# A change to a kernel

A Trainium2 kernel in raw Bass. Each change is traced through the code before it is run; then its result is given, and at the end why.

## The inputs

From the reference program:

~~~python
kernel_name = 'mk_adaln_attn_ffn_d2_seqx_r4_0cb072'
~~~

The reference program's inputs, by name, type and shape:

~~~text
x: float32 [8, 512, 256]
condB_tauraws: float32 [8]
cond_256: float32 [8, 64]
condB_bn2: float32 [8]
cond_1024: float32 [8, 256]
itok_B_0_7: int32 [8]
itok_B_0_6: int32 [8]
L0_cond_tau_ctx: float32 []
L0_cond_Wg: float32 [256, 512]
L0_cond_bg: float32 [256]
L0_cond_Wn1: float32 [64, 256]
L0_cond_bn1: float32 [64]
L0_cond_Wsoma: float32 [256, 256]
L0_cond_bsoma: float32 [256]
L0_cond_Wtemp: float32 [256, 256]
L0_cond_btemp: float32 [256]
L0_cond_Wout: float32 [256, 256]
L0_cond_gamma: float32 [256]
L0_cond_beta: float32 [256]
L0_attn_W_in: float32 [1024, 256]
L0_attn_conv_w: float32 [512, 1, 4]
L0_attn_conv_b: float32 [512]
L0_attn_W_x: float32 [96, 512]
L0_attn_W_dt: float32 [512, 64]
L0_attn_b_dt: float32 [512]
L0_attn_A_raw: float32 [16, 512]
L0_attn_D: float32 [512]
L0_attn_W_out: float32 [256, 512]
L0_cond2_weight: float32 [8, 256, 256]
L0_cond2_bias: float32 [8, 256]
L0_ffn_Wg: float32 [256, 8]
L0_ffn_bg: float32 [8]
L0_ffn_W1: float32 [8, 256, 512]
L0_ffn_b1: float32 [8, 512]
L0_ffn_W2: float32 [8, 512, 256]
L0_ffn_b2: float32 [8, 256]
L1_cond_wi: float32 [1024, 256]
L1_cond_wo: float32 [256, 1024]
L1_cond_common_wi_a: float32 [16, 256]
L1_cond_common_wi_b: float32 [1024, 16]
L1_cond_common_wo_a: float32 [16, 1024]
L1_cond_common_wo_b: float32 [256, 16]
L1_cond_experts_wi_a: float32 [8, 16, 256]
L1_cond_experts_wi_b: float32 [8, 1024, 16]
L1_cond_experts_wo_a: float32 [8, 16, 1024]
L1_cond_experts_wo_b: float32 [8, 256, 16]
L1_attn_Wq: float32 [512, 256]
L1_attn_Wk: float32 [512, 256]
L1_attn_Wv: float32 [2048, 256]
L1_cond2_down_w: float32 [8, 256, 128]
L1_cond2_down_b: float32 [8, 128]
L1_cond2_up_w: float32 [8, 128, 256]
L1_cond2_up_b: float32 [8, 256]
L1_cond2_ln_g: float32 [8, 256]
L1_cond2_ln_b: float32 [8, 256]
L1_ffn_Wg: float32 [256, 32]
L1_ffn_W1: float32 [32, 256, 128]
L1_ffn_W2: float32 [32, 128, 256]
L1_ffn_W3: float32 [32, 256, 128]
L1_ffn_Ws1: float32 [256, 256]
L1_ffn_Ws2: float32 [256, 256]
L1_ffn_Ws3: float32 [256, 256]
~~~

## The kernel

This version passes the check below. Parts that the changes do not touch are left out, as marked.

~~~python
from contextlib import ExitStack
import numpy as np
import concourse.bass as bass
from concourse import mybir
F32 = mybir.dt.float32
BF16 = mybir.dt.bfloat16
I32 = mybir.dt.int32
ALU = mybir.AluOpType
ACT = mybir.ActivationFunctionType
X = mybir.AxisListType.X
P = 128
B = 8
T = 512
TT = T // P
D = 256
# ... lines 16 to 27 left out
NH, RH = 8, 64
# ... lines 29 to 31 left out
N = B * T
CAP = 4 * (B * T * K1) // E1
# ... lines 34 to 36 left out
GR = 4
# ... lines 38 to 43 left out
        self.E, self.K = experts, chosen
# ... lines 45 to 52 left out
M1 = Mixture(E1, K1, CAP)
class Tensors:
    pass
class Chain:
    def __init__(self, eng, sem):
        self.eng, self.sem, self.n = eng, sem, 0
    def step(self, ins):
        ins.then_inc(self.sem, 1)
        self.n += 1
    def all_but(self, k):
        if self.n > k:
            self.eng.wait_ge(self.sem, self.n - k)
    def link(self, ins):
        self.step(ins)
        self.eng.wait_ge(self.sem, self.n)
def build(nc, a, out):
    with ExitStack() as ctx:
# ... lines 70 to 74 left out
        def sem(name, scope=ctx):
            s = scope.enter_context(nc.semaphore(name))
            sems.append(s)
            return s
# ... lines 79 to 89 left out
        tile_no = sb("tile_no", [P, -(-M1.tiles // P)])
# ... lines 91 to 98 left out
        tab_e = sb("tab_e", [1, M1.tiles], I32)
        tab_z = sb("tab_z", [1, M1.tiles], I32)
# ... lines 101 to 103 left out
        for M, n in ((M0, "0"), (M1, "1")):
            M.sorted = dram("sorted" + n, [M.places, ROW])
            M.slots = dram("slots" + n, [P * M.tiles + N * M.K + P * TT * M.K, D])
            M.pairs = M.slots[P * M.tiles:, :]
            M.weight = dram("weight" + n, [B + 1, P, TT * M.K])
        x1d = dram("x1d", [B, P, DC, T])
        modd = dram("modd", [NTR, T])
        bcd = dram("bcd", [2, 2 * NS, T])
        resd = dram("resd", [B, P, TT, D])
# ... lines 113 to 117 left out
        with ExitStack() as st:
            with nc.Block() as block:
                @block.gpsimd
                def _(pool):
                    pool.memset(zeros[:], 0.0).then_inc(masks, 1)
                    for t, v in ((epst, EPS), (ones, 1.0), (mean, 1.0 / D), (ident, 0.0), (tri, 1.0), (carry, 0.0)):
                        pool.memset(t[:], v).then_inc(masks, 1)
                    pool.wait_ge(masks, 7)
                    pool.affine_select(out=ident[:, :], in_=ident[:, :], compare_op=ALU.not_equal, fill=1.0,
                                       base=0, pattern=[[-1, P]], channel_multiplier=1).then_inc(masks, 1)
                    pool.affine_select(out=tri[:, :], in_=tri[:, :], compare_op=ALU.is_ge, fill=0.0,
                                       base=0, pattern=[[1, P]], channel_multiplier=-1).then_inc(masks, 1)
                    pairs = dict(pattern=[[K1, TT], [1, K1]], channel_multiplier=TT * K1)
                    small = dict(allow_small_or_imprecise_dtypes=True)
                    pool.iota(off[:, 0:E0], pattern=[[M0.region, E0]], base=-1, channel_multiplier=0, **small).then_inc(masks, 1)
                    pool.iota(off[:, E0:], pattern=[[M1.region, E1]], base=-1, channel_multiplier=0, **small).then_inc(masks, 1)
                    pool.iota(steps[:, :], pattern=[[P, N // P]], base=0, channel_multiplier=0, **small).then_inc(masks, 1)
                    pool.iota(tile_no[:, :], pattern=[[P, -(-M1.tiles // P)]], base=0, channel_multiplier=1, **small).then_inc(masks, 1)
                    pool.iota(own[:, :, :], base=0, **pairs, **small).then_inc(masks, 1)
                    number_slots(pool, M0).then_inc(masks, 1)
                @block.sync
                def _(sp):
                    sp.wait_ge(masks, 1)
                    for M in (M0, M1):
                        sp.dma_start(M.sorted[M.spare:M.spare + P, :], zeros[:, :]).then_inc(scratch, 16)
                    for q in range(TT * K0):
                        sp.dma_start(M0.pairs[N * K0 + P * q:N * K0 + P * (q + 1), :], zeros[:, 0:D]).then_inc(scratch, 16)
                    sp.dma_start(M0.weight[B], zeros[:, 0:TT * K0]).then_inc(scratch, 16)
                    sp.wait_ge(scratch, (3 + TT * K0) * 16)
        def load_first(st):
# ... lines 148 to 181 left out
            with nc.Block() as block:
                @block.sync
                def _(sp):
                    for t, name in loads:
                        sp.dma_start(t if isinstance(t, bass.AP) else t[:], a[name]).then_inc(ld, 16)
                    sp.dma_start(tau[:, 0:NTR], a["tau"].partition_broadcast(P)).then_inc(ld, 16)
                    sp.dma_start(tau[:, NTR:NTR + 1], a["tau_ctx"].partition_broadcast(P)).then_inc(ld, 16)
                    sp.dma_start(bn2[:, :], a["bn2"].rearrange("(d o) -> d o", o=1)).then_inc(ld, 16)
                    sp.dma_start(bg0[:, :], a["bg0"].partition_broadcast(P)).then_inc(ld, 16)
                    sp.wait_ge(ld, 16 * (len(loads) + 4))
                @block.scalar
                def _(act):
                    act.wait_ge(ld, 16 * (len(loads) + 4))
                    act.wait_ge(exps, 1)
                    act.activation(alpha[:, :], tau[:, :], ACT.Exp).then_inc(exps, 1)
                    act.activation(An[:, :, :], An[:, :, :], ACT.Exp).then_inc(exps, 1)
                    act.wait_ge(exps, 4)
                    act.activation(blend[:, :, :], blend[:, :, :], ACT.Exp).then_inc(exps, 1)
                @block.vector
                def _(dve):
# ... lines 202 to 204 left out
                    ch.step(dve.tensor_copy(ones_b[:, :], ones[:, :]))
                    ch.step(dve.tensor_copy(tri_b[:, :], tri[:, :]))
                    for j in range(JI):
                        for s in range(4):
                            ch.step(dve.tensor_scalar(Dc[:, j, s, :], ident[:, :], cw[:, j, s:s + 1], None, ALU.mult))
                        k = 5 * DC + 1 + 2 * JI + j
                        ch.step(dve.tensor_scalar(Dg[:, j, :], ident[:, :], vec[:, k:k + 1], None, ALU.mult))
# ... lines 212 to 227 left out
                    for j in range(DC):
                        for d in range(NTR):
                            ch.step(dve.tensor_scalar(mix[:, j, d, :], ident[:, :], blend[:, j, d:d + 1], None, ALU.mult))
            return (Wg, Wn1, Wn2, Wsoma, Wtemp, WoutC, Win, Wxd, Wxbc, Wdt, Wo, Wg0, bg0, vec, cw, An, alpha, bn2,
                    mix, Dg, Dc, h1, dts)
        def load_second(st):
# ... lines 234 to 245 left out
            with nc.Block() as block:
                @block.gpsimd
                def _(pool):
                    pool.memset(carry[:], 0.0).then_inc(clear, 1)
                    number_slots(pool, M1).then_inc(clear, 1)
                @block.sync
                def _(sp):
                    for t, name in ((wi, "wi"), (wo, "wo"), (Wg1, "Wg1"),
                                    (Wq, "Wq"), (Wk, "Wk"), (Wv, "Wv"), (Wsh, "Wsh")):
                        sp.dma_start(t if isinstance(t, bass.AP) else t[:], a[name]).then_inc(ld, 16)
            return wi, wo, Lr, Wg1, Wq, Wk, Wv, Wsh, ld
        for M, n in ((M0, "first"), (M1, "second")):
# ... lines 258 to 274 left out
        stage = ctx.enter_context(ExitStack())
# ... lines 276 to 304 left out
        def product(pe, dst, pairs, done=None):
            for i, (lhsT, rhs) in enumerate(pairs):
                last = pe.matmul(dst, lhsT, rhs, start=(i == 0), stop=(i == len(pairs) - 1))
            if done is not None:
                last.then_inc(done, 1)
        def choose(dve, ch, gate_exp, logits, probs, tmp, srt, small, E, K, k=0):
# ... lines 311 to 318 left out
            for t in range(TT):
                ch.step(dve.max(srt[:, t, :], probs[:, t, :]))
            ch.all_but(0)
# ... lines 322 to 325 left out
            for t in range(TT):
                ch.step(dve.tensor_tensor_scan(tmp[:, 2, t, :], tmp[:, 1, t, :], tmp[:, 1, t, :], 0.0,
                                               ALU.add, ALU.max))
            ch.all_but(0)
# ... lines 330 to 363 left out
        def route_tensors(M, st, R):
# ... lines 365 to 375 left out
            v.pw = sb("pw", [P, TT, K], scope=st)
# ... lines 377 to 389 left out
        def count_choices(pe, M, v, bank, k=0):
# ... lines 391 to 399 left out
        def select(dve, ch, M, v, bank, bias=None, k=0):
# ... lines 401 to 416 left out
        def place_pairs(dve, ch, M, v, bank, limit=False, k=0):
            E, K = M.E, M.K
            base = off[:, 0:E0] if M is M0 else off[:, E0:]
            pb, wgt, tmp, srt, small, pl, pw = v.pb, v.wgt, v.tmp, v.srt, v.small, v.pl, v.pw
# ... lines 421 to 424 left out
            ch.step(dve.tensor_tensor(carry[:, 0:E], carry[:, 0:E], ps[:, bank, TT * E:(TT + 1) * E], ALU.add))
# ... lines 426 to 433 left out
            for t in range(TT):
                ch.step(dve.max(srt[:, t, :], tmp[:, 1, t, :]))
            ch.all_but(0)
            ch.link(dve.tensor_scalar(pl[:, :, :], srt[:, :, 0:K], -1.0, float(M.none), ALU.mult, ALU.add))
            dve.tensor_copy(new_slot[:, :, :], slot[:, :, :]).then_inc(r_pl, 1)
            ch.link(dve.scalar_tensor_tensor(out=pw[:, :, :], in0=pl[:, :, :], scalar=float(M.none),
                                             in1=own[:, :, 0:K], op0=ALU.is_equal, op1=ALU.mult))
            dve.tensor_tensor(new_pl[:, :, 0:K], pl[:, :, :], pw[:, :, :], ALU.add).then_inc(r_pl, 1)
            dve.wait_ge(r_pl, (2 + K) * k + 1)
            ch.step(dve.tensor_scalar(slot[:, :, :], slot[:, :, :], float(T * K), None, ALU.add))
            for i in range(K):
# ... lines 445 to 447 left out
                dve.tensor_reduce(pw[:, :, i], tmp[:, 2], X, ALU.add).then_inc(r_pl, 1)
                dve.wait_ge(r_pl, (2 + K) * k + i + 3)
        def store_weights(sp, b, M, v, k=0):
            sp.wait_ge(r_pl, (2 + M.K) * (k + 1))
            sp.dma_start(M.weight[b], v.pw[:, :, :].rearrange("p t k -> p (t k)")).then_inc(r_out, 16)
        def second_tensors(st):
            v = route_tensors(M1, st, K1)
# ... lines 455 to 462 left out
        def second_pe(pe, v, part):
            if part == 0:
                route_logits(pe, M1, 7, ya, Wg1)
# ... lines 466 to 476 left out
            elif part == 4:
                pe.wait_ge(h_hh, ES)
                count_choices(pe, M1, v, 7)
# ... lines 480 to 499 left out
        def second_dve(dve, v):
            ch = Chain(dve, r_st)
            select(dve, ch, M1, v, 7)
            second_hidden(dve, v)
            place_pairs(dve, ch, M1, v, 7, limit=True)
# ... lines 505 to 515 left out
        def second_store(sp, b, v):
            store_weights(sp, b, M1, v)
            sp.wait_ge(h_acc, 2)
            sp.dma_start(resd[b], v.res[:, :, :]).then_inc(r_out, 16)
            sp.wait_ge(r_out, 32)
        def route_second_last(b, loads):
            with ExitStack() as st:
                v = second_tensors(st)
                m = table_tensors(M1, st)
                with nc.Block() as block:
                    @block.gpsimd
                    def _(pool):
                        send_rows(pool, M1, v)
                        pool.wait_ge(M1.listed, 16 * TT * K1 * (b + 1))
                    @block.tensor
                    def _(pe):
                        second_pe(pe, v, 0)
                        count_choices(pe, M1, v, 2)
                        second_pe(pe, v, 1)
                        turn_table(pe, m)
                        second_pe(pe, v, 2)
                        second_pe(pe, v, 3)
                        pe.wait_ge(h_hh, ES)
                        second_pe(pe, v, 5)
                    @block.scalar
                    def _(act):
                        second_act(act, v, 0)
                        second_act(act, v, 1)
                        pad_regions(act, M1, E1 // 2, E1 // 2)
                        second_act(act, v, 2)
                        second_act(act, v, 3)
                    @block.vector
                    def _(dve):
                        ch = Chain(dve, r_st)
                        select(dve, ch, M1, v, 7)
                        place_pairs(dve, ch, M1, v, 2, limit=True)
                        tile_table(dve, M1, m)
                        second_hidden(dve, v)
                        second_sum(dve, v)
                    @block.sync
                    def _(sp):
                        pad_regions(sp, M1, 0, E1 // 2)
                        second_store(sp, b, v)
                        sp.wait_ge(M1.padded, 16 * E1)
                        sp.wait_ge(M1.loaded, 16 * len(loads))
# ... lines 561 to 593 left out
        def route_dve(dve, n, v, ch, k=0):
# ... lines 595 to 622 left out
        def cond_pe(pe, n, c, k):
# ... lines 624 to 647 left out
            elif n in (3, 4, 5, 6):
                for d in (2 * (n - 3), 2 * (n - 3) + 1):
# ... lines 650 to 652 left out
                    for j in range(DC):
                        ins = pe.matmul(ps[:, 6 + j, :], mix[:, j, d, :], c.tr[:, d % 2, j, :],
                                        start=(d == 0), stop=(d == NTR - 1))
                    ins.then_inc(c_sum, 1)
# ... lines 657 to 699 left out
        def cond_dve(dve, n, c, ch, k):
# ... lines 701 to 705 left out
            elif n in (3, 4, 5, 6):
                if n == 3:
                    dve.wait_ge(c_wg, DC * (k + 1))
                    ch.step(dve.tensor_tensor(c.gated[:, :, :], x[:, :, :], c.wg[:, :, :], ALU.mult))
                for d in (2 * (n - 3), 2 * (n - 3) + 1):
                    dve.wait_ge(c_mb[d % 4], 32 * k + 16 * (d // 4 + 1))
                    ch.all_but(0)
# ... lines 713 to 719 left out
                    for j in range(DC):
                        ins = dve.tensor_tensor_scan(c.tr[:, d % 2, j, :], alpha[:, d:d + 1].to_broadcast([P, T]),
                                                     c.gm[:, j, :], 0.0, ALU.mult, ALU.add)
                        if j < DC - 1:
                            ch.step(ins)
                    ins.then_inc(c_tr, 1)
# ... lines 726 to 730 left out
            elif n == 8:
                dve.wait_ge(c_std, k + 1)
                ch.link(dve.reciprocal(c.rstd, c.std))
                for j in range(DC):
                    ch.step(dve.scalar_tensor_tensor(out=y[:, j, :], in0=c.oc[:, j, :], scalar=gamma[:, j:j + 1],
                                                     in1=c.rstd, op0=ALU.mult, op1=ALU.mult))
                for j in range(DC):
                    ch.all_but(0 if j else 1)
# ... lines 739 to 750 left out
        def ahead_pe(pe, n, m, k):
# ... lines 752 to 757 left out
            elif n in (9, 10):
                for j in (2 * (n - 9), 2 * (n - 9) + 1):
                    pe.wait_ge(m_tap, JI * k + j + 1)
                    for s in range(4):
                        ins = pe.matmul(ps[:, 4 + j, s:T], Dc[:, j, 3 - s, :], m.xs[:, j, 0:T - s],
                                        start=(s == 0), stop=(s == 3))
                    ins.then_inc(m_conv, 1)
# ... lines 765 to 882 left out
        def route_last(b, loads):
            M = M0
            with ExitStack() as st:
# ... lines 886 to 888 left out
                with nc.Block() as block:
                    @block.sync
                    def _(sp):
                        sp.dma_start(x1d[b], xm[:, :, :]).then_inc(r_out, 16)
                        load_experts(sp, M, loads)
                        sp.wait_ge(r_out, 32)
                        sp.wait_ge(M.padded, 16 * M.E)
                        sp.wait_ge(M.loaded, 16 * len(loads))
                    @block.gpsimd
                    def _(pool):
                        send_rows(pool, M, v)
                        pool.wait_ge(M.listed, 16 * TT * M.K * (b + 1))
                    @block.tensor
                    def _(pe):
                        for n in range(9):
                            route_pe(pe, n, v)
                        turn_table(pe, m)
                    @block.scalar
                    def _(act):
                        for n in range(9):
                            route_act(act, n, v)
                        pad_regions(act, M, 0, M.E)
                        store_weights(act, b, M, v)
                    @block.vector
                    def _(dve):
                        rt = Chain(dve, r_st)
                        for n in range(9):
                            route_dve(dve, n, v, rt)
                        rt.all_but(0)
                        tile_table(dve, M, m)
        def mixers(m):
            v, c = m.v, m.c
            last = NS * B
            def behind(b):
                return b - 1 if 1 <= b < B else None
            def next_up(b):
                return b + 1 if b + 1 < B else None
            with nc.Block() as block:
                @block.sync
                def _(sp):
# ... lines 929 to 952 left out
                    for b in range(B):
                        k, kc = behind(b), next_up(b)
                        for n in range(NS):
                            N = NS * b + n
# ... lines 957 to 964 left out
                            if n == 10 and b + 2 < B:
# ... lines 966 to 978 left out
                            sp.dma_start(M1.pairs[P * N:P * (N + 1), :], zeros[:, 0:D]).then_inc(z_slots, 16)
                            if n == 13 and kc is not None:
                                store_rows_bc(sp, c, kc)
                    load_subject(B - 1)
                    sp.wait_ge(f_w, 16 * B)
                    sp.wait_ge(z_slots, 16 * last)
                @block.gpsimd
                def _(pool):
                    pool.memset(m.dA[:, :, :, 0:1], 0.0).then_inc(s_cut, 1)
                    for k in range(B - 1):
                        send_rows_in_turn(pool, M0, v, k)
                        pool.wait_ge(M0.listed, 16 * TT * M0.K * (k + 1))
                @block.tensor
                def _(pe):
                    def add_state(N):
                        pe.wait_ge(s_pd, N + 1)
                        for j in range(JI):
                            ins = pe.matmul(ps[:, j, :], ident[:, :], m.hs[:, N % 3, j, :], start=False,
                                            stop=(N % NS == NS - 1))
                        ins.then_inc(s_acc, 1)
# ... lines 999 to 1014 left out
                    for b in range(B):
# ... lines 1016 to 1037 left out
                    pe.wait_ge(s_y, JI * B)
                    out_product()
                @block.scalar
                def _(act):
# ... lines 1042 to 1055 left out
                    for b in range(B):
# ... lines 1057 to 1072 left out
                def _(dve):
# ... lines 1074 to 1110 left out
                    for b in range(B):
                        k, kc = behind(b), next_up(b)
                        for n in range(NS):
                            N = NS * b + n
# ... lines 1115 to 1132 left out
                    gate(B - 1)
                    add_out(B - 1)
        def experts(M, wu, wd, biases=None):
# ... lines 1136 to 1138 left out
            with ExitStack() as st:
# ... lines 1140 to 1178 left out
                with nc.Block() as block:
                    @block.sync
                    def _(sp):
                        def load_rows(t, r, s, row):
                            reuse(sp, e_tx, t - 3)
                            reuse(sp, e_id, t - 3)
                            sp.dma_start(xg[:, s, :], M.sorted[bass.ds(row, P), :]).then_inc(M.gathered[s], 16)
                        pipeline(sp, 0, reader(sp, tab_z, M.spare), (0, load_rows))
                        for s in range(4):
                            sp.wait_ge(M.stored[s], 16 * (NT // 4))
                    @block.gpsimd
                    def _(pool):
                        def keep_slots(t):
                            pool.wait_ge(M.gathered[t % 4], 16 * (t // 4 + 1))
                            pool.tensor_scalar(idt[:, t:t + 1], xg[:, t % 4, D:D + 1], spare[:, t:t + 1], None, ALU.max).then_inc(e_id, 1)
                        def scatter(t):
                            pool.wait_ge(e_id, t + 1)
                            pool.wait_ge(e_od, t + 1)
                            pool.indirect_dma_start(M.slots, bass.IndirectOffsetOnAxis(idt[:, t:t + 1], 0),
                                                    og[:, t % 4, :], None).then_inc(M.stored[t % 4], 16)
                        pool.iota(spare[:, :], pattern=[[P, NT]], base=0, channel_multiplier=1,
                                  allow_small_or_imprecise_dtypes=True).then_inc(e_sp, 1)
                        pool.wait_ge(e_sp, 1)
                        for t in range(AHEAD):
                            keep_slots(t)
                        for t in range(NT):
                            scatter(t)
                            if t + AHEAD < NT:
                                keep_slots(t + AHEAD)
                    @block.tensor
                    def _(pe):
                        def turn_rows(t, r, s, _):
                            pe.wait_ge(M.gathered[s], r * 16 + 16)
                            reuse(pe, e_cx, t - 1)
                            for j in range(DC):
                                ins = pe.transpose(ps[:, s % 2, j * P:(j + 1) * P], xg[:, s, j * P:(j + 1) * P], ident[:, :])
                            ins.then_inc(e_tx, 1)
# ... lines 1216 to 1220 left out
                        def turn_hidden(t, r, s, _):
                            pe.wait_ge(e_hid, t + 1)
                            reuse(pe, e_ch, t - 1)
                            for j in range(JK):
                                ins = pe.transpose(ps[:, 4 + s % 2, j * P:(j + 1) * P], hd[:, s % 2, j * P:(j + 1) * P],
                                                   ident[:, :])
                            ins.then_inc(e_th, 1)
# ... lines 1228 to 1232 left out
                        pipeline(pe, 4, reader(pe, tab_e, E - 1), (0, turn_rows), (1, up), (3, turn_hidden), (4, down))
                    @block.scalar
                    def _(act):
                        def copy_rows(t, r, s, _):
                            act.wait_ge(e_tx, t + 1)
                            reuse(act, e_up, t - 1)
                            act.activation(xT[:, s % 2, :], ps[:, s % 2, 0:D], ACT.Copy).then_inc(e_cx, 1)
                        def silu(t, r, s, _):
                            act.wait_ge(e_up, t + 1)
                            reuse(act, e_hid, t - 1)
                            act.activation(pre[:, s % 2, 0:H1], ps[:, 2 + s % 2, 0:H1], ACT.Silu).then_inc(e_act, 1)
                        def gelu(t, r, s, _):
                            act.wait_ge(e_pre, t + 1)
                            reuse(act, e_th, t - 1)
                            act.activation(hd[:, s % 2, :], pre[:, s % 2, :], ACT.Gelu).then_inc(e_hid, 1)
                        def copy_hidden(t, r, s, _):
                            act.wait_ge(e_th, t + 1)
                            reuse(act, e_dn, t - 1)
                            act.activation(hT[:, s % 2, :], ps[:, 4 + s % 2, 0:JK * P], ACT.Copy).then_inc(e_ch, 1)
                        pipeline(act, 3, None, (0, copy_rows), (1, silu if gated else gelu), (3, copy_hidden))
                    @block.vector
                    def _(dve):
                        def gate(t, r, s, _):
                            dve.wait_ge(e_act, t + 1)
                            reuse(dve, e_th, t - 1)
                            dve.tensor_tensor(hd[:, s % 2, :], pre[:, s % 2, 0:H1], ps[:, 2 + s % 2, H1:2 * H1],
                                              ALU.mult).then_inc(e_hid, 1)
                        def add_bias(t, r, s, e):
                            dve.wait_ge(e_up, t + 1)
                            reuse(dve, e_hid, t - 1)
                            dve.tensor_tensor(pre[:, s % 2, :], ps[:, 2 + s % 2, 0:width], biases[0][:, e, :],
                                              ALU.add).then_inc(e_pre, 1)
                        def finish(t, r, s, e):
                            dve.wait_ge(e_dn, t + 1)
                            reuse(dve, M.stored[s], r * 16)
                            if gated:
                                ins = dve.tensor_copy(og[:, s, :], ps[:, 6 + s % 2, 0:D])
                            else:
                                ins = dve.tensor_tensor(og[:, s, :], ps[:, 6 + s % 2, 0:D], biases[1][:, e, :], ALU.add)
                            ins.then_inc(e_od, 1)
                        pipeline(dve, 4, None if gated else reader(dve, tab_e, E - 1), (1, gate if gated else add_bias), (4, finish))
        def fetch_first(sp, b):
            for t in range(TT):
                sp.dma_start(rg[:, t, :], M0.pairs.rearrange("(b t p k) d -> b t p (k d)", t=TT, p=P, k=K0)[b, t]
# ... lines 1277 to 1283 stand in the diff
                acc = sb("qacc", [P, GR, TT, D], scope=st)
# ... lines 1285 to 1337 stand in the diff
            v.yy = sb("ayy", [P, DC, T], scope=st)
            v.yc = sb("ayc", [P, DC, T], scope=st)
            v.sq = sb("asq", [P, DC, T], scope=st)
            v.sd = sb("asd", [P, T], scope=st)
            v.rstd = sb("arstd", [P, T], scope=st)
            return v
        def adapter_pe(pe, v, part):
            if part == 0:
                product(pe, ps[:, 5, :], [(wa[:, k * P:(k + 1) * P], xa[:, k, :]) for k in range(DC)], d_z)
            elif part == 1:
                pe.wait_ge(d_za, 1)
                for j in range(DC):
                    product(pe, ps[:, 6 - j, :], [(wa[:, DC * P + j * P:DC * P + (j + 1) * P], v.z[:, :])], d_u)
            elif part == 2:
                pe.wait_ge(d_y, DC)
                product(pe, ps[:, 7, :], [(mean[:, :], v.yy[:, k, :]) for k in range(DC)], d_mn)
            else:
                pe.wait_ge(d_sq, DC)
                product(pe, ps[:, 6, :], [(mean[:, :], v.sq[:, k, :]) for k in range(DC)], d_var)
        def adapter_act(act, v, part):
            vec2 = wa[:, DC * P + D:]
            if part == 0:
                act.wait_ge(d_z, 1)
                act.activation(v.z[:, :], ps[:, 5, :], ACT.Relu, bias=vec2[:, 0:1]).then_inc(d_za, 1)
            elif part == 1:
                for j in range(DC):
                    act.wait_ge(d_yc, j + 1)
                    act.activation(v.sq[:, j, :], v.yc[:, j, :], ACT.Square).then_inc(d_sq, 1)
            else:
                act.wait_ge(d_var, 1)
                act.activation(v.sd[:, :], ps[:, 6, :], ACT.Sqrt, bias=epst[:, :]).then_inc(d_sd, 1)
        def adapter_sum(dve, v):
            bu = wa[:, DC * P + D + 1:DC * P + D + 3]
            for j in range(DC):
                dve.wait_ge(d_u, j + 1)
                dve.scalar_tensor_tensor(out=v.yy[:, j, :], in0=ps[:, 6 - j, :], scalar=bu[:, j:j + 1],
                                         in1=xa[:, j, :], op0=ALU.add, op1=ALU.add).then_inc(d_y, 1)
            dve.wait_ge(d_mn, 1)
            for j in range(DC):
                dve.wait_ge(d_y, j + 1)
                dve.tensor_tensor(v.yc[:, j, :], v.yy[:, j, :], ps[:, 7, :], ALU.subtract).then_inc(d_yc, 1)
        def adapter_norm(dve, v):
            ch = Chain(dve, d_st)
            lng, lnb = wa[:, DC * P + D + 3:DC * P + D + 5], wa[:, DC * P + D + 5:]
# ... lines 1382 to 1384 left out
            for j in range(DC):
                ch.step(dve.scalar_tensor_tensor(out=ya[:, j, :], in0=v.yc[:, j, :], scalar=lng[:, j:j + 1],
                                                 in1=v.rstd[:, :], op0=ALU.mult, op1=ALU.mult))
            for j in range(DC):
                ch.all_but(1)
                ch.step(dve.tensor_scalar(ya[:, j, :], ya[:, j, :], lnb[:, j:j + 1], None, ALU.add))
        def adapter_last(loads):
            with ExitStack() as st:
                v = adapter_tensors(st)
                with nc.Block() as block:
                    @block.sync
                    def _(sp):
                        load_experts(sp, M1, loads)
                    @block.tensor
                    def _(pe):
                        for part in range(4):
                            adapter_pe(pe, v, part)
                    @block.scalar
                    def _(act):
                        for part in range(3):
                            adapter_act(act, v, part)
                    @block.vector
                    def _(dve):
                        adapter_sum(dve, v)
                        adapter_norm(dve, v)
# ... lines 1410 to 1415 left out
        def combine_and_feed(b, before):
            M = M0
            with ExitStack() as st:
                acc = sb("qacc", [P, TT, D], scope=st)
# ... lines 1420 to 1426 left out
                with nc.Block() as block:
                    @block.sync
                    def _(sp):
                        sp.dma_start(x[:, :, :], x1d[b]).then_inc(q_ld, 16)
                    @block.tensor
                    def _(pe):
                        for i in range(4):
                            q = slice(2 * R * i, 2 * R * (i + 1))
# ... lines 1435 to 1437 left out
                        for t in range(TT):
                            pe.wait_ge(q_acc, t + 1)
                            for j in range(DC):
                                pe.transpose(ps[:, j, t * P:(t + 1) * P], acc[:, t, j * P:(j + 1) * P],
# ... lines 1442 to 1446 left out
                        for f in range(JF):
# ... lines 1448 to 1453 left out
                            if f == 2:
                                if before is not None:
                                    pe.wait_ge(d_y, DC)
                                for h in range(2):
                                    for i in range(4):
                                        q = slice(2 * R * i, 2 * R * (i + 1))
# ... lines 1460 to 1465 left out
                        for k in range(JF):
                            pe.wait_ge(l_r, k + 1)
                            for j in range(DC):
                                ins = pe.matmul(ps[:, 6 + j, :], woe[:, k, j * P:(j + 1) * P], hid[:, k, :],
                                                start=(k == 0), stop=(k == JF - 1))
                        ins.then_inc(l_o, 1)
                    @block.scalar
                    def _(act):
                        if before is not None:
                            adapter_act(act, v, 0)
                        for f in range(JF):
                            act.wait_ge(l_h, f + 1)
                            act.activation(hid[:, f, :], ps[:, 1 + f % 2, :], ACT.Relu).then_inc(l_r, 1)
                            if before is not None and f in (2, 5):
                                adapter_act(act, v, 1 + f // 4)
                        act.wait_ge(l_o, 1)
                        for j in range(DC):
                            act.activation(y[:, j, :], ps[:, 6 + j, :], ACT.Copy).then_inc(l_oc, 1)
                    @block.vector
                    def _(dve):
                        ch = Chain(dve, q_st)
                        for t in range(TT):
# ... lines 1488 to 1490 left out
                            ch.link(dve.tensor_scalar(acc[:, t, :], rg[:, t, 0:D], pw[:, 2 * t:2 * t + 1], None, ALU.mult))
                            dve.scalar_tensor_tensor(out=acc[:, t, :], in0=rg[:, t, D:2 * D],
                                                     scalar=pw[:, 2 * t + 1:2 * t + 2],
                                                     in1=acc[:, t, :], op0=ALU.mult, op1=ALU.add).then_inc(q_acc, 1)
# ... lines 1495 to 1500 left out
                        dve.wait_ge(q_ld, 16)
# ... lines 1502 to 1515 left out
        def attention(b, before):
            NPJ = NH + 4 * TT
            with ExitStack() as st:
                Q = sb("Q", [P, NH // 2, T], scope=st)
                Kt = sb("Kt", [P, NH // 2, T], scope=st)
                V = sb("V", [P, TT, NH * D], scope=st)
# ... lines 1522 to 1532 left out
                with nc.Block() as block:
                    @block.gpsimd
                    def _(pool):
                        if before is not None:
                            send_rows(pool, M1, v)
                            pool.wait_ge(M1.listed, b * (16 * TT * K1))
                    @block.sync
                    def _(sp):
                        sp.dma_start(ids[0:1, 1:2], a["profile"][b]).then_inc(d_id, 16)
                        sp.wait_ge(d_id, 16)
                        profile = sp.value_load(ids[0:1, 1:2], min_val=0, max_val=7)
                        sp.dma_start(wa[:, :], a["Wad"][profile]).then_inc(d_w, 16)
                        load_lora(sp, b + 1)
                        fetch_first(sp, b + 1)
                        if before is not None:
                            second_store(sp, before, v)
                        sp.wait_ge(d_w, 16)
                    @block.tensor
                    def _(pe):
                        def project(i):
# ... lines 1553 to 1559 left out
                            if i < NH:
                                W, j = (Wq, i) if i < NH // 2 else (Wk, i - NH // 2)
                                pairs = [(W[:, k, j * P:(j + 1) * P], y[:, k, :]) for k in range(DC)]
                            else:
                                t, n = (i - NH) // 4, (i - NH) % 4
                                pairs = [(y[:, k, t * P:(t + 1) * P], Wv[:, k, n * 512:(n + 1) * 512])
                                         for k in range(DC)]
                            product(pe, ps[:, bank_of(i), :], pairs, a_pj)
                        def scores(u):
# ... lines 1569 to 1573 left out
                            for tt in range(2):
                                t = 2 * q + tt
                                for hh in range(2):
                                    o = RH * hh
                                    ins = pe.matmul(ps[:, 2 * hh + tt, :], Q[o:o + RH, i, t * P:(t + 1) * P],
                                                    Kt[o:o + RH, i, :], start=True, stop=True)
                            ins.then_inc(p_s, 1)
                        def turn(u, m):
# ... lines 1582 to 1587 left out
                            for s in range(4):
                                ins = pe.transpose(ps[:, 4 + m % 2, s * P:(s + 1) * P],
                                                   pp[:, u % 2, s, m * P:(m + 1) * P], ident[:, :])
                            ins.then_inc(p_tp, 1)
                        def values(h):
# ... lines 1593 to 1597 left out
                            for j in range(DC):
                                for m in range(TT):
                                    ins = pe.matmul(ps[:, 6 + j, :], V[:, m, h * D + j * P:h * D + (j + 1) * P],
                                                    pT[:, i % 2, h % 2, m, :], start=(h == 0 and m == 0),
                                                    stop=(h == NH - 1 and m == TT - 1))
                            ins.then_inc(p_pv, 1)
# ... lines 1604 to 1678 left out
                    def _(dve):
# ... lines 1680 to 1703 left out
                        maxima(0)
                        normalise(0)
                        for u in range(NH):
                            if u + 1 < NH:
                                maxima(u + 1)
                            turned(u, 1)
                            if u + 1 < NH:
                                normalise(u + 1)
                            turned(u, 3)
                        dve.wait_ge(p_pv, NH)
                        for j in range(DC):
                            ch.step(dve.tensor_tensor(xa[:, j, :], x[:, j, :], ps[:, 6 + j, :], ALU.add))
        def clear_semaphores():
            nums = sorted(s.num for s in sems[first_sem:])
            heads = [n for n in nums if n - 1 not in nums]
            tails = [n for n in nums if n + 1 not in nums]
            with nc.Block() as block:
                @block.sync
                def _(sp):
                    for head, tail in zip(heads, tails):
                        sp.sem_clear(range(head, tail + 1))
        with ExitStack() as st:
            ws = sb("ws", [P, DC * D + DC], scope=st)
            xm = sb("xm", [P, DC, T], scope=st)
            (Wg, Wn1, Wn2, Wsoma, Wtemp, WoutC, Win, Wxd, Wxbc, Wdt, Wo, Wg0, bg0, vec, cw, An, alpha, bn2,
             mix, Dg, Dc, h1, dts) = load_first(st)
            bg, bsoma, btemp, gamma, beta = (vec[:, DC * i:DC * (i + 1)] for i in range(5))
            bn1 = vec[:, 5 * DC:5 * DC + 1]
            convb, bdt = (vec[:, 5 * DC + 1 + JI * i:5 * DC + 1 + JI * (i + 1)] for i in range(2))
            with ExitStack() as st1:
                mixers(mixer_tensors(st1))
                clear_semaphores()
            W0u = sb("W0u", [P, E0, DC, H0], scope=st)
            W0d = sb("W0d", [P, E0, JH, D], scope=st)
            b1 = sb("b1", [P, E0, H0], scope=st)
            b2 = sb("b2", [P, E0, D], scope=st)
            loads = [(W0u[:, :, :, :], a["W0u"]), (W0d[:, :, :, :], a["W0d"]),
                     (b1[:, :, :].rearrange("p e h -> p (e h)"), a["b1"].partition_broadcast(P)),
                     (b2[:, :, :].rearrange("p e h -> p (e h)"), a["b2"].partition_broadcast(P))]
            route_last(B - 1, loads)
            clear_semaphores()
            experts(M0, W0u, W0d, biases=(b1, b2))
            clear_semaphores()
        stage.close()
# ... lines 1748 to 1755 stand in the diff
        l_w, l_lo, l_h, l_r = (sem("l_" + n, stage) for n in ("lora_loaded", "first_product", "hidden_product",
                                                             "hidden_relu"))
        l_o, l_oc = sem("l_out_product", stage), sem("l_out_copied", stage)
        a_pj, a_ea = sem("a_projected", stage), sem("a_copied", stage)
        d_id, d_w, d_z, d_za, d_u, d_y = (sem("d_" + n, stage) for n in ("profile_loaded", "weights", "down_product", "relu",
                                                                 "up_product", "sum_ready"))
        d_mn, d_yc, d_sq, d_var, d_sd, d_st = (sem("d_" + n, stage) for n in ("mean", "centred", "squares", "variance",
                                                                      "deviation", "dve_step"))
        p_s, p_mx, p_ex, p_nm, p_st = (sem("p_" + n, stage) for n in ("scores", "maxima", "exps", "normalised", "dve_step"))
        p_wm = sem("p_exponential_loaded", stage)
        p_tp, p_ta, p_td, p_pv = (sem("p_" + n, stage) for n in ("turned", "copied_act", "copied_dve", "values"))
        with ExitStack() as st:
            wi, wo, Lr, Wg1, Wq, Wk, Wv, Wsh, weights_in = load_second(st)
            wa = sb("wa", [P, DC * P + D + 7], scope=st)
            xa = sb("xa", [P, DC, T], scope=st)
            ya = sb("ya", [P, DC, T], scope=st)
            pw = sb("pw_next", [P, TT * K0], scope=st)
            rg = sb("rg", [P, TT, K0 * D], scope=st)
            with nc.Block() as block:
                @block.sync
                def _(sp):
                    load_lora(sp, 0)
                    fetch_first(sp, 0)
                    sp.wait_ge(weights_in, 16 * 7)
            clear_semaphores()
            combine_and_feed(0, None)
            attention(0, None)
            clear_semaphores()
            with nc.Fori(1, B) as b:
                combine_and_feed(b, b - 1)
                attention(b, b - 1)
                clear_semaphores()
            W1u = sb("W1u", [P, E1, DC, 2 * H1], scope=st)
            W1d = sb("W1d", [P, E1, 1, D], scope=st)
            loads = [(W1u[:, :, :, :], a["W1u"]), (W1d[:, :, :, :], a["W1d"])]
            adapter_last(loads)
            route_second_last(B - 1, loads)
            clear_semaphores()
            experts(M1, W1u, W1d)
            clear_semaphores()
        combine_second()
def kxm(w):
    w = np.asarray(w)
    return np.ascontiguousarray(w.reshape(w.shape[0] // P, P, w.shape[1]).transpose(1, 0, 2))
# ... lines 1800 to 1808 left out
def arrays_of(i):
# ... lines 1810 to 1812 left out
    h = {
        "x": g["x"].transpose(0, 2, 1).reshape(B, DC, P, T).transpose(0, 2, 1, 3),
# ... lines 1815 to 1834 left out
        "subject": np.concatenate([g["itok_B_0_7"], np.zeros(1, np.int32)]).reshape(B + 1, 1, 1), "profile": g["itok_B_0_6"].reshape(B, 1, 1),
# ... lines 1836 to 1848 left out
def kernel(**inputs):
# ... lines 1850 to 1855 left out
    out = nc.dram_tensor("out", (B, T, D), F32, kind="ExternalOutput").ap()
# ... lines 1857 to 1859 left out
~~~

## The check

Each version is built for the chip and then run in the instruction-level simulator with its race detector on. The run must end, and the outputs must be finite and agree with the reference within bounds. A version can fail by a data race, a semaphore race, a deadlock, NaN or inf, wrong values, a read of memory that it has not written, or a refusal by the build. The simulator fills memory that was never written with NaN and refuses most reads of bytes that still belong to an earlier tile.

## Change 1, to the kernel above

~~~diff
--- before.py
+++ after.py
@@ -1277,7 +1277,7 @@
                              ).then_inc(M0.fetched[t], 16)
             sp.dma_start(pw[:, :], M0.weight[b]).then_inc(M0.fetched[TT], 16)
         def combine_second():
-            M, H = M1, TT // 2
+            M = M1
             with ExitStack() as st:
                 pw = sb("qpw", [P, B, TT * M.K], scope=st)
                 rg = sb("qrg", [P, GR, TT, M.K * D], scope=st)
@@ -1285,53 +1285,46 @@
                 with nc.Block() as block:
                     @block.sync
                     def _(sp):
-                        def load(r):
+                        sp.dma_start(pw[:, :, :], M.weight[0:B].rearrange("b p c -> p b c")).then_inc(q_ld, 16)
+                        for r in range(B):
                             s = r % GR
-                            for h in range(2):
-                                half = slice(H * h, H * (h + 1))
+                            for t in range(TT):
                                 if r >= GR:
-                                    sp.wait_ge(q_out[s][h], 16 * (r // GR))
-                                sp.dma_start(acc[:, s, half, :], resd[r][:, half, :]).then_inc(q_res[s][h], 16)
-                                sp.dma_start(rg[:, s, half, :],
-                                             M.pairs.rearrange("(b t p k) d -> b p t (k d)", t=TT, p=P, k=M.K)[r][:, half, :]
-                                             ).then_inc(q_res[s][h], 16)
-                        def store(r):
+                                    sp.wait_ge(q_out[s][t], 16 * (r // GR))
+                                sp.dma_start(acc[:, s, t, :], resd[r][:, t, :]).then_inc(q_res[s][t], 16)
+                                sp.dma_start(rg[:, s, t, :],
+                                             M.pairs.rearrange("(b t p k) d -> b t p (k d)", t=TT, p=P, k=M.K)[r, t]
+                                             ).then_inc(q_res[s][t], 16)
+                        for s in range(GR):
+                            for t in range(TT):
+                                sp.wait_ge(q_out[s][t], 16 * (B // GR))
+                    @block.scalar
+                    def _(act):
+                        for r in range(B):
                             s = r % GR
-                            for h in range(2):
-                                half = slice(H * h, H * (h + 1))
-                                sp.wait_ge(q_acc, H * (2 * r + h + 1))
-                                sp.dma_start(out.rearrange("b (t p) d -> b p t d", p=P)[r][:, half, :],
-                                             acc[:, s, half, :]).then_inc(q_out[s][h], 16)
-                        sp.dma_start(pw[:, :, :], M.weight[0:B].rearrange("b p c -> p b c")).then_inc(q_ld, 16)
-                        for r in range(GR):
-                            load(r)
-                        for r in range(B):
-                            store(r)
-                            if r + GR < B:
-                                load(r + GR)
-                        for s in range(GR):
-                            for h in range(2):
-                                sp.wait_ge(q_out[s][h], 16 * (B // GR))
+                            for t in range(TT):
+                                act.wait_ge(q_acc, TT * r + t + 1)
+                                act.dma_start(out.rearrange("b (t p) d -> b t p d", p=P)[r, t], acc[:, s, t, :]
+                                              ).then_inc(q_out[s][t], 16)
                     @block.vector
                     def _(dve):
                         ch = Chain(dve, q_st)
                         dve.wait_ge(q_ld, 16)
                         for r in range(B):
                             s = r % GR
-                            for h in range(2):
-                                dve.wait_ge(q_res[s][h], 32 * (r // GR + 1))
+                            for t in range(TT):
+                                dve.wait_ge(q_res[s][t], 32 * (r // GR + 1))
                                 for k in range(M.K):
-                                    for t in range(H * h, H * (h + 1)):
-                                        if k:
-                                            ch.all_but(H - 1 if k < M.K - 1 else H * (h + 1) - 1 - t)
-                                        ins = dve.scalar_tensor_tensor(
-                                            out=acc[:, s, t, :], in0=rg[:, s, t, k * D:(k + 1) * D],
-                                            scalar=pw[:, r, M.K * t + k:M.K * t + k + 1], in1=acc[:, s, t, :],
-                                            op0=ALU.mult, op1=ALU.add)
-                                        if k < M.K - 1:
-                                            ch.step(ins)
-                                        else:
-                                            ins.then_inc(q_acc, 1)
+                                    if k:
+                                        ch.all_but(0)
+                                    ins = dve.scalar_tensor_tensor(
+                                        out=acc[:, s, t, :], in0=rg[:, s, t, k * D:(k + 1) * D],
+                                        scalar=pw[:, r, M.K * t + k:M.K * t + k + 1], in1=acc[:, s, t, :],
+                                        op0=ALU.mult, op1=ALU.add)
+                                    if k < M.K - 1:
+                                        ch.step(ins)
+                                    else:
+                                        ins.then_inc(q_acc, 1)
         def adapter_tensors(st):
             v = Tensors()
             v.z = sb("az", [P, T], scope=st)
@@ -1748,8 +1741,8 @@
         del sems[stage_sem:]
         h_up, h_si, h_hh, h_dn, h_acc, h_xt, h_st = (sem("shared_" + n, stage) for n in ("up", "silu", "hidden", "down", "accumulated",
                                                                             "x_turned", "stored"))
-        q_res = [[sem(f"combine_loaded_{r}_{h}", stage) for h in range(2)] for r in range(GR)]
-        q_out = [[sem(f"combine_out_stored_{r}_{h}", stage) for h in range(2)] for r in range(GR)]
+        q_res = [[sem(f"combine_loaded_{r}_{t}", stage) for t in range(TT)] for r in range(GR)]
+        q_out = [[sem(f"combine_out_stored_{r}_{t}", stage) for t in range(TT)] for r in range(GR)]
         l_wi, l_do, l_wo = sem("l_first_weight_ready", stage), sem("l_second_product", stage), sem("l_second_weight_ready", stage)
         q_x, l_id = sem("combine_x_ready", stage), sem("l_subject_loaded", stage)
         q_ld, q_acc, q_tr, q_st = (sem("combine_" + n, stage) for n in ("loaded", "summed", "turned", "step"))
~~~

### Trace

1. Hunks in diff order.
 - `M, H = M1, TT // 2` becomes `M = M1`; the name `H` goes away in `combine_second`.
 - The sync body: the `load`/`store` helpers over two halves become one loop over `r` and `t`, loading `acc[:, s, t, :]` and `rg[:, s, t, :]`, with `q_out[s][t]` and `q_res[s][t]`.
 - A new scalar body issues the output DMAs, waiting `q_acc`, incrementing `q_out[s][t]`.
 - The vector body: the loop nest becomes r, t, k, with `ch.all_but(0)` before each `k > 0`.
 - `q_res` and `q_out` become GR by TT lists instead of GR by 2.

2. Constants: T = 512 and P = 128 give TT = 4; GR = 4, B = 8. K1 is defined in a left-out line, so K is kept symbolic. Slots are `s = r % GR`; each slot is used twice, r = s and r = s + 4.

3. Is any use of `H` left? The new body of `combine_second` names `M`, `TT`, `GR`, `B`, `D`, `P`, `pw`, `rg`, `acc`, and no `H` or `half`. The definition is not needed any more.

4. Operand shapes of the loads. `resd` is [B, P, TT, D], so `resd[r][:, t, :]` is [128, 256], matching `acc[:, s, t, :]` from `acc = sb("qacc", [P, GR, TT, D])`. `M.pairs` is `M.slots[P * M.tiles:, :]` with N*K rows and N = B*T = 4096. The rearrangement "(b t p k) d -> b t p (k d)" leaves b = 4096*K/(4*128*K) = 8. Indexing `[r, t]` leaves [128, K*256], matching `rg[:, s, t, :]`. In the removed form "b p t (k d)" followed by `[r][:, half, :]`, row ((b*4 + t)*128 + p)*K + k was read for the same (t, p, k), so the same bytes reach the same columns. The last trip r = 7, t = 3 starts at row (7*4+3)*128*K = 3968K and ends at row 4096K, which is inside the array.

5. The output operand. `out.rearrange("b (t p) d -> b t p d", p=P)[r, t]` is [128, 256], token t*128 + p, the same mapping as the removed "b p t d". Source and destination agree in dtype F32 as far as the unchanged declarations show (`out` is F32). Each (r, t) is written once.

6. Is a DMA legal from the scalar engine? The Trainium skill's DMA page says a DMA issued from ACT is HWDGE, like one from SP. It is a plain copy from SBUF to DRAM with no cast, no accumulation and no transpose. `route_last` also stores weights with `act`. The operand has 128 partitions outermost, with contiguous 1 KiB rows: far from the 65,535 descriptor limit.

7. First trips of sync. `pw` is loaded, +16 to `q_ld`. For r = 0..3 the condition `if r >= GR` is false, so 16 pairs of loads are issued; each `q_res[s][t]` gets 16 from `acc` and 16 from `rg`, total 32. Vector waits `32 * (r // GR + 1)` = 32 there. Can the wait be met by a mixture with a later round? The next loads on that semaphore are at r = s + 4, behind `sp.wait_ge(q_out[s][t], 16)`. That value comes only from the store of (s, t), which follows `q_acc`, which follows vector's wait on 32. So no round-1 increment is possible before the round-0 wait is met, and 32 requires both full DMAs. For r = 4..7 the wait is 64, again the sum of all issued DMAs.

8. Vector, r = 0, t = 0: waits `q_ld` 16 and `q_res[0][0]` 32. For k = 0 the instruction reads `acc`, `rg`, `pw` and writes `acc`. If K > 1 it goes through `ch.step`, making n = 1. For k = 1, `ch.all_but(0)` waits `q_st` >= 1 before reading the sum. This matters because the Trainium skill's VectorE page says that a same-engine read after write is not safe without a semaphore. The last k increments `q_acc` instead of `q_st`. At t = 1, the n count goes on from K-1 steps; the next instruction touches another slice `acc[:, s, 1, :]`, so no dependence on the unfinished last k of t = 0 exists. With general K, tile number m = 4r + t has passed m*(K-1) steps before, and `all_but(0)` at k waits for m*(K-1) + k: all issued. Each wait names increments already issued earlier on the same queue, so it cannot block for ever.

9. Could the removed waits matter? The old `all_but(H - 1 ...)` let other instructions remain outstanding; the new argument 0 is stricter. For the in-place operand the two accesses have identical addresses, element by element, so `out` over `in1` is not a shifted overlap. The scalar is a [128, 1] column `pw[:, r, K*t + k]`, inside [P, B, TT*K].

10. Scalar waits: `act.wait_ge(q_acc, TT * r + t + 1)`. Vector's increments are one per (r, t), in the order r then t: (0,0) gives 1, (0,3) gives 4, (4,0) gives 17, (7,3) gives 32. The wait for (4,0) is 4*4+0+1 = 17; for (7,3) it is 32. Does a value V imply that the right tile is done? Vector is strict FIFO by the skill's TensorE page, and the increment is attached to the producing instruction. Between consecutive last-k instructions with K > 1 there is also a step wait; either way the increments belong to one in-order engine. So value V means that tiles 0..V-1 were summed.

11. Slot reuse at r = 4, t = 0. Sync waits `q_out[0][0]` >= 16, i.e. the store of (0,0) has landed, all 16 increments from one DMA. The store has then read `acc[:, 0, 0, :]`. Is `rg[:, 0, 0, :]` also free? The store was issued after `q_acc` >= 1, set by the last reader of that `rg` slice. So both overwrites are ordered. Middle trip r = 5, t = 2: `q_out[1][2]` >= 16, from the store of (1,2), issued after `q_acc` >= 7. It closes in the same way.

12. Can the second store on one `q_out[s][t]` spoil the first wait? The store of (4,0) needs `q_acc` 17, which needs vector to see 64 on `q_res[0][0]`, which needs loads issued after the wait for 16. It cannot come early. Final waits are 16 * (8 // 4) = 32 for every s and t: two stores each, all landed before the block ends.

13. Progress. Sync blocks first at (4,0), having issued all 32 loads of round 0; vector can therefore do tiles 0..15, scalar stores them, and sync advances in the same order (4,0), (4,1). No cycle between the engines: scalar waits for vector, vector for sync's loads, sync for scalar's stores of the previous round and, at the end, of the last.

14. Stale semaphore values. `experts(M1, W1u, W1d)` is followed by `clear_semaphores()`, which covers `sems[first_sem:]`, and the new lists are created by `sem(..., stage)`, which appends to `sems`. `q_acc`, `q_ld` and `q_st`, used in `combine_and_feed`, are cleared before `combine_second`; the position of `first_sem` lies in left-out lines that the change does not move.

15. Semaphore budget. Lists grow from 8 + 8 to 16 + 16, so +16 against the 256 on the core, of which some are reserved. The printed second-stage names sum to about 78 with the new lists; the first stage is closed before by `stage.close()`. The outer-scope and expert counts are left out, so the total cannot be formed. SBUF buffers do not grow.

16. Weighing. Shapes, orders, counts and reuse all close. The riskiest new access is the overwrite of `acc` and `rg` by sync while scalar issues the stores, closed by `sp.wait_ge(q_out[s][t], 16 * (r // GR))`. The remaining risk is the unseen semaphore total. The forecast is that the version passes.

Verdict before the run: it passes the check (chance of passing: 93 in 100).

### Result

The version passed the check.

## Why change 1 passed

A near version produced NaN or inf:

~~~text
NonfiniteError: slots1 has 120832 nan elements, 92.1875%
~~~

From that version to this one:

~~~diff
--- before.py
+++ after.py
@@ -1294,5 +1294,5 @@
                                 sp.dma_start(acc[:, s, t, :], resd[r][:, t, :]).then_inc(q_res[s][t], 16)
                                 sp.dma_start(rg[:, s, t, :],
-                                             M.slots.rearrange("(b t p k) d -> b t p (k d)", t=TT, p=P, k=M.K)[r, t]
+                                             M.pairs.rearrange("(b t p k) d -> b t p (k d)", t=TT, p=P, k=M.K)[r, t]
                                              ).then_inc(q_res[s][t], 16)
                         for s in range(GR):
~~~

The place most easily broken is the base of the `rg` load. `M.slots` has a front of `P * M.tiles` rows, and only `M.pairs = M.slots[P * M.tiles:, :]` starts at pair 0. The passing load reads `M.pairs.rearrange(...)[r, t]`, the same rows as the half-sized loads it replaces.

The near version indexed `M.slots` instead, so `[0, 0]` fell in the front. There `keep_slots` takes the maximum of each row's stored id and `spare`, an iota giving row P*t + p, so likely only padding rows land there. Rows belonging to real pairs go past the front and leave theirs unwritten.

The message fits one such load: 120832 / 0.921875 = 131072 elements, which is 128 * K * 256 for K = 4. That is 512 rows, 472 of them NaN and 40 written. That it is the first load is likely, since the message names `slots1` but no instruction. The NaN fill of unwritten memory is the check's own rule.

The finer loop holds by its own waits: `q_res[s][t]` at 32 per round before the sum, `q_acc` at `TT * r + t + 1` before the store, `q_out[s][t]` before slot reuse.

On a chip. No chip run of this version is shown, and a pass in the simulator leaves that open.

The trace in hindsight. Step 4 decided it on the data side: the new index reads the same rows of `M.pairs` as the removed one. Steps 7 to 13 closed the ordering.

Step 4 is false in "N*K rows" and "leaves b = 4096*K/(4*128*K) = 8": the declaration adds `P * TT * M.K`, so `M.pairs` has 4096K + 512K = 4608K rows and b has size 9. The end row 4096K for r = 7, t = 3 is still right and inside.

Step 16 put the main risk in slot reuse; the near run shows the base of the read was another. Steps 14 and 15 rested on left-out lines (`first_sem`, the total of semaphores); the pass settles both for the build and the simulator.

To carry over. When a DRAM load is re-cut into smaller pieces, recompute its row numbers from the tensor's declared base and full row count, and check who writes exactly those rows.
